# A change to a kernel

A Trainium2 kernel in raw Bass. Each change is traced through the code before it is run; then its result is given, and at the end why.

## The inputs

From the reference program:

~~~python
kernel_name = 'mk_adaln_attn_ffn_d1_seqx_r8_3a2bba'
~~~

The reference program's inputs, by name, type and shape:

~~~text
x: float32 [4, 256, 256]
fside_BxSxS_0: float32 [4, 256, 256]
cond_512: float32 [4, 64]
L0_cond_w: float32 [256]
L0_cond_u: float32 [256]
L0_attn_key: float32 [2, 256, 256]
L0_attn_value: float32 [2, 256, 256]
L0_attn_Wqkv: float32 [768, 256]
L0_attn_bqkv: float32 [768]
L0_attn_Wproj: float32 [256, 256]
L0_attn_bproj: float32 [256]
L0_cond2_w: float32 [256]
L0_cond2_u: float32 [256]
L0_ffn_gate_w: float32 [64, 256]
L0_ffn_gate_bias: float32 [64]
L0_ffn_w1: float32 [64, 64, 256]
L0_ffn_w2: float32 [64, 256, 64]
L0_ffn_shared_up: float32 [256, 256]
L0_ffn_shared_down: float32 [256, 256]
~~~

## The kernel

This version passes the check below. Parts that the changes do not touch are left out, as marked.

~~~python
from contextlib import ExitStack
import concourse.bass as bass
from concourse import mybir
P = 128
B, S, C = 4, 256, 256
TOK = B * S
KC = C // P
H, HD = 16, 16
HB = H // KC
QT = S // P
E, I = 64, 64
G, GT, TOPK = 8, 4, 6
EG = E // G
TILES = E * I // P
SHARED = 256 // P
NT = TILES + SHARED
UNITS = 2 * NT
RT = 2 * QT
LAG = 10
ENTRY = 4
GAP = 1
ALONE = 12
TD = 64
ROLE = 4
STACK = ROLE * HD
MAXROW = 96
HT = 512
SCALE = float(HD) ** 0.5
SLOTS = 3
RING = 4
HEAD = NT + RING
PRING = 8
BIG = 1.0e30
NONE = -3.0e38
F32 = mybir.dt.float32
F32R = mybir.dt.float32r
I32 = mybir.dt.int32
ALU = mybir.AluOpType
ACT = mybir.ActivationFunctionType
AX_X = mybir.AxisListType.X
V_W1, V_U1, V_W2, V_U2, V_BQ, V_BK, V_BP = (KC * n for n in range(7))
NVEC = 7 * KC
def bass_adaln_attn_ffn(nc, xT, fT, cond, vecs, w_in, w_out, gate_w, bv, gate_bias, tiles, out):
    gates = nc.dram_tensor("gates", (NT, 2, TOK), F32, kind="Internal").ap()
    with ExitStack() as ctx:
        def sb(name, shape, dt=F32):
            return ctx.enter_context(nc.sbuf_tensor(name, shape, dt))
        def sem(name):
            return ctx.enter_context(nc.semaphore(name))
        ps = ctx.enter_context(nc.psum_tensor("ps", [P, 8, 512], F32))
        x_sb = sb("x_sb", [P, KC, TOK])
        f_sb = sb("f_sb", [P, KC, TOK])
        vec = sb("vec", [P, NVEC])
        wi = sb("wi", [P, KC, 3 * C])
        wo = sb("wo", [P, KC, C])
        gw = sb("gw", [P, KC, E])
        bvb = sb("bvb", [P, C])
        gbb = sb("gbb", [P, E])
        ident = sb("ident", [P, P])
        tsum = sb("tsum", [P, B])
        tex = sb("tex", [P, B])
        tden = sb("tden", [P, B])
        tf = sb("tf", [P, B])
        thalf = sb("thalf", [P, B])
        cfac = sb("cfac", [P, B])
        dexp = sb("dexp", [P, 2 * KC])
        dbase = sb("dbase", [P, 2 * KC])
        decay = ps[:, 5, 0:2 * KC * B].rearrange("p (n b) -> p n b", b=B)
        clip = sb("clip", [P, 4, KC, S])
        gkv = clip[:, 0:2]
# ... lines 71 to 83 left out
        k_st = sb("k_st", [P, SLOTS, HB, S], F32R)
# ... lines 85 to 126 left out
        raw = clip[:].rearrange("p k c s -> p k (c s)")
        spread = ex[:].rearrange("p k c s -> p k (c s)")
        t_hi = sb("t_hi", [P, RING, 2 * C], F32R)
        t_lo = sb("t_lo", [P, RING, 2 * C], F32R)
        relu, sq, act = (scan[:, 2 * n:2 * n + 2].rearrange("p k c s -> p k (c s)") for n in range(3))
        act_hi, act_lo = (x[:].rearrange("p k c s -> p k (c s)") for x in (qk_hi, qk_lo))
        res = f_sb[:].rearrange("p c (k s) -> p c k s", k=2)
        ld_f = [sem(f"ld_f{b}") for b in range(B)]
        ld_x = [sem(f"ld_x{b}") for b in range(B)]
        ld_vec, ld_w, ld_gate = sem("ld_vec"), sem("ld_w"), sem("ld_gate")
        fill_ready, ld_fill = sem("fill_ready"), sem("ld_fill")
        ld_stack = [sem(f"ld_stack{n}") for n in range(SLOTS)]
        ld_rows = [sem(f"ld_rows{n}") for n in range(SLOTS)]
        ld_raw = [sem(f"ld_raw{i}") for i in range(RING)]
        ld_spread = [sem(f"ld_spread{i}") for i in range(RING)]
        st_ones, st_gates = sem("st_ones"), sem("st_gates")
        st_out = sem("st_out")
        pool_const, dve_const, ident_ready = sem("pool_const"), sem("dve_const"), sem("ident_ready")
        minus_ready, rest_ready = sem("minus_ready"), sem("rest_ready")
        tsum_ready, setup_exp, setup_step, decay_ready = sem("tsum_ready"), sem("setup_exp"), sem("setup_step"), sem("decay_ready")
        clip_ready, ex_ready, pool_pre, esum_ready = sem("clip_ready"), sem("ex_ready"), sem("pool_pre"), sem("esum_ready")
        fwd_ready, bwd_ready, numden_ready, den_ready = sem("fwd_ready"), sem("bwd_ready"), sem("numden_ready"), sem("den_ready")
        ln1_ready, lnsum1_ready, rec1_ready, hid1_ready = sem("ln1_ready"), sem("lnsum1_ready"), sem("rec1_ready"), sem("hid1_ready")
        misc_full = [sem(f"misc_full{i}") for i in range(2)]
        misc_free = [sem(f"misc_free{i}") for i in range(2)]
        qk_hi_ready, qk_lo_ready, v_ready = sem("qk_hi_ready"), sem("qk_lo_ready"), sem("v_ready")
        s_ready, max_ready, nmax_hi_ready, nmax_lo_ready = sem("s_ready"), sem("max_ready"), sem("nmax_hi_ready"), sem("nmax_lo_ready")
        t_ready, prob_ready, pv_ready, o_raw_ready = sem("t_ready"), sem("prob_ready"), sem("pv_ready"), sem("o_raw_ready")
        rsum_ready, o_tok_ready, o_ch_ready, x1_ready = sem("rsum_ready"), sem("o_tok_ready"), sem("o_ch_ready"), sem("x1_ready")
        clip2_ready, ex2_ready, lne2_ready, lnsum2_ready, rec2_ready = sem("clip2_ready"), sem("ex2_ready"), sem("lne2_ready"), sem("lnsum2_ready"), sem("rec2_ready")
        hid2_ready, hid_hi_ready, hid_lo_ready = sem("hid2_ready"), sem("hid_hi_ready"), sem("hid_lo_ready")
        gex_ready, route, wful_ready, w_ch_ready = sem("gex_ready"), sem("route"), sem("wful_ready"), sem("w_ch_ready")
        t_hi_ready, t_lo_ready, h_ready, relu_ready = sem("t_hi_ready"), sem("t_lo_ready"), sem("h_ready"), sem("relu_ready")
        sq_ready, act_ready, act_hi_ready, act_lo_ready = sem("sq_ready"), sem("act_ready"), sem("act_hi_ready"), sem("act_lo_ready")
        down_done, res_ready = sem("down_done"), sem("res_ready")
        def slot(b, half):
            return (KC * b + half) % SLOTS
        def turn(b, half):
            return (KC * b + half) // SLOTS + 1
        def bank_s(n):
            return ps[:, n % 2 if n < H * (B - 1) else 0, :].rearrange("p (t k) -> p t k", t=QT)
        def bank_t(n):
            return ps[:, 2 + n % 2 if n < H * (B - 1) - HB else 2, :].rearrange("p (t q) -> p t q", t=QT)
        def bank_o():
            return ps[:, 4, 0:S]
        jobs = [("q", 0), ("k", 0), ("v", 0)]
        for b in range(2):
# ... lines 174 to 180 left out
        job_no = {job: n for n, job in enumerate(jobs)}
        def job_bank(job):
            return ps[:, 6 + job_no[job] % 2, :]
        def job_begin(eng, job):
            n = job_no[job]
            if n >= 2:
                eng.wait_ge(misc_free[n % 2], n // 2)
        def job_sem(job):
            return misc_full[job_no[job] % 2]
        def job_wait(eng, job):
            n = job_no[job]
            eng.wait_ge(misc_full[n % 2], n // 2 + 1)
        def job_free(job):
            return misc_free[job_no[job] % 2]
        ROUTE_STEPS = 42
        def bank_h(k):
            return ps[:, k, :]
        def bank_acc(oc, half):
            return ps[:, ((3, 5), (2, 4))[half][oc], :]
        def unit_bank(n):
            return n % 2 if n >= ALONE else 1
        def unit_at(s):
            n = s - ENTRY if s < ENTRY + SHARED else s - ENTRY - GAP
            return n if n >= 0 and (s < ENTRY + SHARED or n >= SHARED) else None
        def head_slot(n):
            early = H + HB <= n < 2 * H
            return H + HB + LAG + (n - H - HB) // 2 if early else n + LAG
        def shifted_at(g):
            return [n for n in range(H * B) if head_slot(n) == g]
        def values_at(g):
            return [n // 4 for n in range(3, H * B, 4) if head_slot(n) + 1 == g]
        def tail_slot(b):
            return head_slot(H * b + H - 1) + 2
        def tok(b):
            return slice(b * S, (b + 1) * S)
        block = ctx.enter_context(nc.Block())
        @block.sync
        def _(sp):
            def load_f(b):
                sp.dma_start(f_sb[:, :, tok(b)], fT[:, :, tok(b)]).then_inc(ld_f[b], 16)
            def load_x(b):
                sp.dma_start(x_sb[:, :, tok(b)], xT[:, :, tok(b)]).then_inc(ld_x[b], 16)
            sp.dma_start(vec[:], vecs).then_inc(ld_vec, 16)
            sp.dma_start(cond_sb[:], cond.partition_broadcast(P)).then_inc(ld_vec, 16)
            load_f(0)
            load_x(0)
            sp.dma_start(wi[:], w_in).then_inc(ld_w, 16)
            load_f(1)
            load_x(1)
            sp.dma_start(bvb[:], bv.partition_broadcast(P)).then_inc(ld_w, 16)
            sp.wait_ge(fill_ready, 2)
            for st, r0, r1 in ((q_st, STACK, MAXROW), (k_st, STACK, MAXROW), (k_st, MAXROW, MAXROW + 2)):
                sp.dma_start(st[r0:r1].rearrange("p n h s -> p (n h) s").bitcast(F32),
                             fill[r0:r1].unsqueeze(1).broadcast_to([r1 - r0, SLOTS * HB, S])).then_inc(ld_fill, 16)
            def load_raw(t, k):
                sp.dma_start(raw[:, k], tiles[t]).then_inc(ld_raw[k], 16)
            def load_spread(half, t, k):
                sp.dma_start(spread[:, k], gates[t, :, half * HT:(half + 1) * HT].unsqueeze(1).broadcast_to([2, P // 2, HT])
                             ).then_inc(ld_spread[k], 16)
            def store_gates(half):
                sp.wait_ge(w_ch_ready, half + 1)
                sp.dma_start(gates[SHARED:NT, :, half * HT:(half + 1) * HT].rearrange("t r s -> (t r) s"),
                             w_ch[:]).then_inc(st_gates, 16)
                sp.wait_ge(st_gates, 16 * (half + 1))
            def next_raw(n, t, k):
                sp.wait_ge(t_lo_ready, n - RING + 1)
                load_raw(t, k)
            def next_spread(n, half, t, k):
                sp.wait_ge(act_ready, n - RING + 1)
                load_spread(half, t, k)
            def load_unit(n, half, t, k):
                next_raw(n, t, k)
                next_spread(n, half, t, k)
            def load_stack(b, half):
                n = slot(b, half)
                if turn(b, half) > 1:
                    sp.wait_ge(t_ready, HB * (KC * b + half - SLOTS + 1))
                for w in range(2):
                    for m, (part, ready) in enumerate(((qk_hi, qk_hi_ready), (qk_lo, qk_lo_ready))):
                        sp.wait_ge(ready, 4 * b + 2 * w + half + 1)
                        for role in ((m, m + 2), (2 * m, 2 * m + 1))[w]:
                            sp.dma_start((q_st, k_st)[w][role * HD:(role + 1) * HD, n].bitcast(F32),
                                         part[:, w, half].bitcast(F32)).then_inc(ld_stack[n], 16)
            def load_rows(b, half):
                for n, (src, ready) in enumerate(((nmax_hi, nmax_hi_ready), (nmax_lo, nmax_lo_ready))):
                    sp.wait_ge(ready, KC * b + half + 1)
                    dst = q_st[MAXROW + n:MAXROW + n + 1, slot(b, half)]
                    sp.dma_start(dst.rearrange("p h (t q) -> p (h t) q", t=QT).bitcast(F32),
                                 src[:, half, :].bitcast(F32)).then_inc(ld_rows[slot(b, half)], 16)
            load_stack(0, 0)
            load_stack(0, 1)
            load_f(2)
            load_x(2)
            sp.dma_start(wo[:], w_out).then_inc(ld_w, 16)
            load_f(3)
            load_x(3)
            sp.dma_start(gw[:], gate_w).then_inc(ld_gate, 16)
            sp.dma_start(gbb[:], gate_bias.partition_broadcast(P)).then_inc(ld_gate, 16)
            sp.dma_start(gates[0:SHARED].rearrange("t r (c s) -> (t r c) s", s=S),
                         fill[MAXROW:MAXROW + 2 * SHARED * B]).then_inc(st_ones, 16)
            for b in range(B - 1):
                load_rows(b, 0)
                load_stack(b + 1, 0)
                if b == B - 2:
                    sp.wait_ge(ex_ready, 4 * B)
                    sp.wait_ge(esum_ready, 4 * B)
# ... lines 287 to 322 left out
            for half in range(2):
                for oc in range(KC):
                    sp.wait_ge(res_ready, 2 * half + oc + 1)
                    sp.dma_start(out[:, oc, half * HT:(half + 1) * HT], res[:, oc, half, :]).then_inc(st_out, 16)
            sp.wait_ge(st_out, 16 * 2 * KC)
        @block.gpsimd
        def _(pool):
# ... lines 330 to 334 left out
            def products(b):
                f = f_sb[:, :, tok(b)]
                pool.wait_ge(ld_f[b], 16)
                if b > 0:
                    pool.wait_ge(bwd_ready, 8 * b)
                pool.wait_ge(ex_ready, 4 * b + 2)
                g.tensor_tensor(ekv[:], ex[:, 0], f, ALU.mult).then_inc(pool_pre, 1)
                for n in range(2):
                    pool.wait_ge(ex_ready, 4 * b + 3 + n)
                    g.tensor_tensor(gk[:, n], gk[:, n], ex[:, 0], ALU.subtract).then_inc(pool_pre, 1)
                    pool.wait_ge(pool_pre, 5 * b + 2 * n + 2)
                    g.tensor_tensor(gkv[:, n], gk[:, n], f, ALU.mult).then_inc(pool_pre, 1)
            def sums(b, n, which):
                pool.wait_ge(pool_pre, 5 * b + 2 * n + (3, 2)[which])
                pool.wait_ge(fwd_ready, 8 * b + 4 * n + (4, 2)[which])
                row = 2 * which + n
                g.tensor_tensor(scan[:, row], scan[:, row], (gkv, gk)[which][:, n], ALU.add).then_inc(esum_ready, 1)
            def add_logs1(b):
                pool.wait_ge(ln1_ready, 2 * (b + 1))
                g.tensor_tensor(den1[:], den1[:], ex[:, 3], ALU.add).then_inc(lnsum1_ready, 1)
            def add_logs2(b):
                pool.wait_ge(lne2_ready, 2 * (b + 1))
                g.tensor_tensor(den2[:, b % 3], den2[:, b % 3], ex2[:], ALU.add).then_inc(lnsum2_ready, 1)
            def split_hidden(b):
                pool.wait_ge(hid_hi_ready, b + 1)
                g.tensor_tensor(hid_lo[:, :, tok(b)], hid2[:], hid_hi[:, :, tok(b)].bitcast(F32),
                                ALU.subtract).then_inc(hid_lo_ready, 1)
# ... lines 362 to 381 left out
            def square(n, k):
                if not isinstance(n, int) or n >= 2:
                    pool.wait_ge(act_ready, n - 1)
                pool.wait_ge(relu_ready, n + 1)
                g.tensor_tensor(sq[:, k], relu[:, k], relu[:, k], ALU.mult).then_inc(sq_ready, 1)
# ... lines 387 to 398 left out
        def _(sc):
            a = nc.scalar
            a.preload_act_table_set("natural_log_exp_and_others")
            sc.wait_ge(ld_vec, 32)
            for n, v in enumerate((V_W1, V_W2)):
                a.activation(dexp[:, n * KC:(n + 1) * KC], vec[:, v:v + KC], ACT.Exp).then_inc(setup_exp, 1)
            sc.wait_ge(setup_exp, 2)
            a.activation(dbase[:], dexp[:], ACT.Exp, scale=-1.0).then_inc(setup_exp, 1)
            sc.wait_ge(tsum_ready, 1)
            a.activation(tex[:], tsum[:], ACT.Exp, scale=-1.0).then_inc(setup_exp, 1)
            def exponentials(b, first, last):
                if b > 0 and first == 0:
                    sc.wait_ge(esum_ready, 4 * b)
                    sc.wait_ge(bwd_ready, 8 * b)
                    sc.wait_ge(lnsum1_ready, b)
                for i in range(first, last):
                    n = (0, 3, 1, 2)[i]
                    sc.wait_ge(clip_ready, 6 * b + (1, 2, 4, 6)[i])
                    a.activation(ex[:, n], clip[:, n], ACT.Exp, scale=1.0 if n < 3 else -1.0).then_inc(ex_ready, 1)
                if last == 4:
                    sc.wait_ge(ex_ready, 4 * b + 2)
                    a.activation(ex[:, 3], ex[:, 3], ACT.Ln, bias=1.0).then_inc(ln1_ready, 1)
            def log_den(b):
                sc.wait_ge(den_ready, 2 * b + 1)
                a.activation(den1[:], den1[:], ACT.Ln).then_inc(ln1_ready, 1)
            def reciprocal1(b):
                sc.wait_ge(lnsum1_ready, b + 1)
                a.activation(den1[:], den1[:], ACT.Exp, scale=-1.0).then_inc(rec1_ready, 1)
            def evacuate_qk(b, w):
                if b > 0:
                    for half in range(KC):
                        sc.wait_ge(ld_stack[slot(b - 1, half)], 128 * turn(b - 1, half))
                job = ("qk"[w], b)
                job_wait(sc, job)
                for t in range(KC):
                    u = (V_BQ, V_BK)[w] + t
                    a.activation(qk_hi[:, w, t], job_bank(job)[:, t * S:(t + 1) * S], ACT.Identity,
                                 bias=vec[:, u:u + 1]).then_inc(qk_hi_ready, 1)
            def evacuate_rest(b, w):
                job = ("qk"[w], b)
                sc.wait_ge(rest_ready, 2 * (b - 1) + w + 1)
                for t in range(KC):
                    u = (V_BQ, V_BK)[w] + t
                    a.activation(qk_lo[:, w, t], job_bank(job)[:, t * S:(t + 1) * S], ACT.Identity,
                                 bias=vec[:, u:u + 1]).then_inc(qk_lo_ready, 1)
                sc.wait_ge(qk_lo_ready, 4 * b + 2 * w + 2)
                sc.sem_inc(job_free(job), 1)
            def evacuate_v(b):
                job = ("v", b)
                if b == 0:
                    sc.wait_ge(dve_const, 1)
                if b > 1:
                    sc.wait_ge(pv_ready, 4 * (b - 1))
                job_wait(sc, job)
                for t in range(QT):
                    src = job_bank(job)[:, t * C:(t + 1) * C].rearrange("p (h d) -> p h d", d=HD)
                    a.activation(v_aug[:, b % 2, t, :, 0:HD], src, ACT.Copy).then_inc(v_ready, 1)
                sc.wait_ge(v_ready, QT * (b + 1))
                sc.sem_inc(job_free(job), 1)
            def negate_max(b, half):
                job = ("m", b, half)
                job_wait(sc, job)
                if b > 0:
                    sc.wait_ge(ld_rows[slot(b - 1, half)], 32 * turn(b - 1, half))
                a.activation(nmax_hi[:, half], job_bank(job)[0:H, 0:P], ACT.Copy, scale=-1.0).then_inc(nmax_hi_ready, 1)
            def probabilities(b, first, last):
                for h in range(first, last):
                    n = H * b + h
                    sc.wait_ge(t_ready, n + 1)
                    if n >= PRING:
                        sc.wait_ge(pv_ready, (n - PRING) // 4 + 1)
                    a.activation(prob[:, n % PRING], bank_t(n), ACT.Exp, scale=SCALE).then_inc(prob_ready, 1)
            def evacuate_o(b, grp):
                sc.wait_ge(pv_ready, 4 * b + grp + 1)
                if b > 0:
                    n = job_no[("ot", b - 1, 1)]
                    sc.wait_ge(misc_full[n % 2], n // 2 + 1)
                a.activation(o_raw[:, grp], bank_o(), ACT.Copy).then_inc(o_raw_ready, 1)
            def evacuate_o_ch(b):
                job_wait(sc, ("oc", b))
                if b > 0:
                    n = job_no[("proj", b - 1)]
                    sc.wait_ge(misc_full[n % 2], n // 2 + 1)
                a.activation(o_ch[:], job_bank(("oc", b)).rearrange("p (t q) -> p t q", t=KC), ACT.Copy).then_inc(o_ch_ready, 1)
                sc.wait_ge(o_ch_ready, b + 1)
                sc.sem_inc(job_free(("oc", b)), 1)
            def second_exp(b):
                sc.wait_ge(clip2_ready, b + 1)
                a.activation(ex2[:], ex2[:], ACT.Exp, scale=-1.0).then_inc(ex2_ready, 1)
                sc.wait_ge(den_ready, 2 * b + 2)
                a.activation(den2[:, b % 3], den2[:, b % 3], ACT.Ln).then_inc(lne2_ready, 1)
                sc.wait_ge(ex2_ready, b + 1)
                a.activation(ex2[:], ex2[:], ACT.Ln, bias=1.0).then_inc(lne2_ready, 1)
            def second_rec(b):
                sc.wait_ge(lnsum2_ready, b + 1)
                a.activation(den2[:, b % 3], den2[:, b % 3], ACT.Exp, scale=-1.0).then_inc(rec2_ready, 1)
            def round_hidden(b):
                sc.wait_ge(hid2_ready, b + 1)
                a.activation(hid_hi[:, :, tok(b)], hid2[:], ACT.Copy).then_inc(hid_hi_ready, 1)
            def gate_exp(b):
                job = ("gate", b)
                job_wait(sc, job)
                if b == 2:
                    sc.wait_ge(route, ROUTE_STEPS)
                a.activation(gex[:, b % 2 * QT:(b % 2 + 1) * QT],
                             job_bank(job)[:, 0:QT * E].rearrange("p (t e) -> p t e", t=QT), ACT.Exp,
                             scale=-1.0).then_inc(gex_ready, 1)
                sc.wait_ge(gex_ready, b + 1)
                sc.sem_inc(job_free(job), 1)
            def evacuate_w(half):
                job_wait(sc, ("wt", half))
                if half > 0:
                    sc.wait_ge(st_gates, 16)
                a.activation(w_ch[:], job_bank(("wt", half))[0:E, :], ACT.Copy).then_inc(w_ch_ready, 1)
                sc.wait_ge(w_ch_ready, half + 1)
                sc.sem_inc(job_free(("wt", half)), 1)
            def split_hi(n, k, turns):
                sc.wait_ge(ld_raw[k], 16 * turns)
                if not isinstance(n, int) or n >= RING:
                    sc.wait_ge(down_done, n - RING + 1)
                a.activation(t_hi[:, k], raw[:, k], ACT.Copy).then_inc(t_hi_ready, 1)
            def rectify(n, k):
                sc.wait_ge(h_ready, n + 1)
                if isinstance(n, int) and n == 0:
                    sc.wait_ge(numden_ready, 4 * B)
                if not isinstance(n, int) or n >= 2:
                    sc.wait_ge(sq_ready, n - 1)
                bank = unit_bank(n) if isinstance(n, int) else k
                a.activation(relu[:, k], bank_h(bank), ACT.Relu).then_inc(relu_ready, 1)
            def round_act(n, k):
                sc.wait_ge(act_ready, n + 1)
                if isinstance(n, int) and n == 0:
                    for half in range(KC):
                        sc.wait_ge(ld_stack[slot(B - 1, half)], 128 * turn(B - 1, half))
                if not isinstance(n, int) or n >= 2:
                    sc.wait_ge(down_done, n - 1)
                a.activation(act_hi[:, k], act[:, k], ACT.Copy).then_inc(act_hi_ready, 1)
# ... lines 536 to 631 left out
        def _(dve):
            v = nc.vector
            TT = v.tensor_tensor
            v.memset(fill[0:MAXROW], 0.0).then_inc(fill_ready, 1)
            v.memset(fill[MAXROW:P], 1.0).then_inc(fill_ready, 1)
            v.memset(v_aug[:, :, :, :, HD:32], 1.0).then_inc(dve_const, 1)
            v.memset(gsum[:, :, G:G + 4], NONE).then_inc(dve_const, 1)
            def clips(b):
# ... lines 640 to 646 left out
                dve.wait_ge(ld_x[b], 16)
                v.tensor_scalar(clip[:, 3], x_sb[:, :, tok(b)], -41.0, None, ALU.max).then_inc(clip_ready, 1)
                for n, u in enumerate((V_U1, V_U2)):
                    for c in range(KC):
                        v.tensor_scalar(clip[:, 1 + n, c], f[:, c], vec[:, u + c:u + c + 1], 30.0,
                                        ALU.add, ALU.min).then_inc(clip_ready, 1)
            dve.wait_ge(ld_vec, 32)
            v.tensor_reduce(tsum[:], cond_sb[:], AX_X, ALU.add).then_inc(tsum_ready, 1)
            dve.wait_ge(setup_exp, 4)
            v.tensor_scalar(tden[:], tex[:], 1.0, None, ALU.add).then_inc(setup_step, 1)
            dve.wait_ge(setup_step, 1)
            v.reciprocal(tf[:], tden[:]).then_inc(setup_step, 1)
            dve.wait_ge(setup_step, 2)
            v.tensor_scalar(thalf[:], tf[:], 0.5, 0.5, ALU.mult, ALU.add).then_inc(setup_step, 1)
            v.tensor_scalar(cfac[:], tf[:], 0.2, 0.8, ALU.mult, ALU.add).then_inc(setup_step, 1)
            dve.wait_ge(setup_step, 4)
            for n in range(2 * KC):
                v.tensor_scalar(decay[:, n], thalf[:], dbase[:, n:n + 1], None, ALU.mult).then_inc(decay_ready, 1)
            clips(0)
            def scans(b, n, which, back):
                if not back:
                    if b == 0 and n == 0 and which == 1:
                        dve.wait_ge(decay_ready, 2 * KC)
                    if b > 0:
                        dve.wait_ge(numden_ready, 4 * (b - 1) + 2 * n + 2 - which)
                    if which == 1:
                        dve.wait_ge(ex_ready, 4 * b + 1)
                    else:
                        dve.wait_ge(pool_pre, 5 * b + 1)
                for c in range(KC):
                    src = (ekv[:, c], ex[:, 0, c])[which]
                    dst = scan[:, 4 * back + 2 * which + n, c]
                    if back:
                        src, dst = src[:, ::-1], dst[:, ::-1]
                    v.tensor_tensor_scan(dst, decay[:, n * KC + c, b:b + 1].broadcast_to([P, S]), src, 0.0,
                                         ALU.mult, ALU.add).then_inc((fwd_ready, bwd_ready)[back], 1)
            def num_den(b, n, which):
                if n == 0 and b > 0:
                    dve.wait_ge(hid1_ready, b)
                if n == 1 and b > 2:
                    dve.wait_ge(hid2_ready, b - 2)
                dst = ((num1[:], num2[:, b % 3]), (den1[:], den2[:, b % 3]))[which][n]
                dve.wait_ge(esum_ready, 4 * b + 2 * n + 2 - which)
                dve.wait_ge(bwd_ready, 8 * b + 4 * n + (4, 2)[which])
                row = 2 * which + n
                TT(dst, scan[:, row], scan[:, 4 + row], ALU.add).then_inc(numden_ready, 1)
                if which == 1:
                    dve.wait_ge(numden_ready, 4 * b + 2 * n + 1)
                    v.tensor_scalar(dst, dst, 1e-8, None, ALU.max).then_inc(den_ready, 1)
            def first_sums(which):
                dve.wait_ge(pool_pre, (3, 2)[which])
                dve.wait_ge(fwd_ready, (4, 2)[which])
                row = 2 * which
                TT(scan[:, row], scan[:, row], (gkv, gk)[which][:, 0], ALU.add).then_inc(esum_ready, 1)
            def first_logs():
                dve.wait_ge(ln1_ready, 2)
                TT(den1[:], den1[:], ex[:, 3], ALU.add).then_inc(lnsum1_ready, 1)
            def hidden1(b):
                dve.wait_ge(rec1_ready, b + 1)
                dve.wait_ge(numden_ready, 4 * b + 2)
                if b > 0:
                    job_wait(dve, ("v", b - 1))
                v.scalar_tensor_tensor(hid1[:], num1[:], cfac[:, b:b + 1], den1[:], ALU.mult,
                                       ALU.mult).then_inc(hid1_ready, 1)
            def split_qk(b, w):
                u = (V_BQ, V_BK)[w]
                job = ("qk"[w], b)
                dve.wait_ge(qk_hi_ready, 4 * b + 2 * w + 2)
                for t in range(KC):
                    v.scalar_tensor_tensor(qk_lo[:, w, t], job_bank(job)[:, t * S:(t + 1) * S],
                                           vec[:, u + t:u + t + 1], qk_hi[:, w, t].bitcast(F32), ALU.add,
                                           ALU.subtract).then_inc(qk_lo_ready, 1)
                dve.wait_ge(qk_lo_ready, 4 * b + 2 * w + 2)
                dve.sem_inc(job_free(job), 1)
            def maximum(b, h):
                n = H * b + h
                dve.wait_ge(s_ready, n + 1)
                if b > 1 and h == 0:
                    n2 = job_no[("m", b - 2, 1)]
                    dve.wait_ge(misc_full[n2 % 2], n2 // 2 + 1)
                v.tensor_reduce(mx[:, b % 2, h], bank_s(n), AX_X, ALU.max).then_inc(max_ready, 1)
            def low_max(b, half):
                job = ("m", b, half)
                dve.wait_ge(nmax_hi_ready, KC * b + half + 1)
                v.scalar_tensor_tensor(nmax_lo[:, half], job_bank(job)[0:H, 0:P], -1.0, nmax_hi[:, half].bitcast(F32),
                                       ALU.mult, ALU.subtract).then_inc(nmax_lo_ready, 1)
                dve.wait_ge(nmax_lo_ready, KC * b + half + 1)
                dve.sem_inc(job_free(job), 1)
            def normalise(b):
                for qt in range(QT):
                    job = ("ot", b, qt)
                    job_wait(dve, job)
                    src = job_bank(job).rearrange("p (h c) -> p h c", c=32)
                    if b > 0 and qt == 0:
                        n = job_no[("proj", b - 1)]
                        dve.wait_ge(misc_full[n % 2], n // 2 + 1)
                    v.reciprocal(rsum[:, qt], src[:, :, HD]).then_inc(rsum_ready, 1)
                    dve.wait_ge(rsum_ready, QT * b + qt + 1)
                    TT(o_tok[:, qt], src[:, :, 0:HD], rsum[:, qt].unsqueeze(2).broadcast_to([P, H, HD]),
                       ALU.mult).then_inc(o_tok_ready, 1)
                    dve.wait_ge(o_tok_ready, QT * b + qt + 1)
                    dve.sem_inc(job_free(job), 1)
            def residual(b):
                job = ("proj", b)
                job_wait(dve, job)
                for c in range(KC):
                    v.scalar_tensor_tensor(x1[:, c, tok(b)], job_bank(job)[:, c * S:(c + 1) * S],
                                           vec[:, V_BP + c:V_BP + c + 1], x_sb[:, c, tok(b)], ALU.add,
                                           ALU.add).then_inc(x1_ready, 1)
                dve.wait_ge(x1_ready, KC * (b + 1))
                dve.sem_inc(job_free(job), 1)
                if b > 0:
                    dve.wait_ge(lnsum2_ready, b)
                v.tensor_scalar(ex2[:], x1[:, :, tok(b)], -41.0, None, ALU.max).then_inc(clip2_ready, 1)
            def hidden2(b):
                dve.wait_ge(rec2_ready, b + 1)
                dve.wait_ge(numden_ready, 4 * b + 4)
                if b == 0:
                    dve.wait_ge(ld_fill, 48)
                    dve.wait_ge(st_ones, 16)
                if b > 0:
                    dve.wait_ge(hid_hi_ready, b)
                    dve.wait_ge(hid_lo_ready, b)
                    n = job_no[("gate", b - 1)]
                    dve.wait_ge(misc_full[n % 2], n // 2 + 1)
                v.scalar_tensor_tensor(hid2[:], num2[:, b % 3], cfac[:, b:b + 1], den2[:, b % 3], ALU.mult,
                                       ALU.mult).then_inc(hid2_ready, 1)
            def router(half):
                count = [half * ROUTE_STEPS]
                def step(ins):
                    ins.then_inc(route, 1)
                    count[0] += 1
                def settled():
                    dve.wait_ge(route, count[0])
# ... lines 781 to 861 left out
            def split_lo(n, k):
                dve.wait_ge(t_hi_ready, n + 1)
                TT(t_lo[:, k], raw[:, k], t_hi[:, k].bitcast(F32), ALU.subtract).then_inc(t_lo_ready, 1)
            scans(0, 0, 1, 0)
            scans(0, 0, 1, 1)
# ... lines 867 to 876 left out
            split_qk(0, 0)
            scans(0, 1, 0, 0)
            split_qk(0, 1)
            scans(0, 1, 0, 1)
            num_den(0, 1, 1)
            num_den(0, 1, 0)
            clips(1)
            scans(1, 0, 1, 0)
            scans(1, 0, 1, 1)
            scans(1, 0, 0, 0)
            scans(1, 0, 0, 1)
            num_den(1, 0, 1)
            for g in range(H * (B - 1)):
                b, s = g // H, g % H
                maximum(b, s)
                if s == 0:
                    if b > 0:
                        low_max(b - 1, 1)
                    num_den(b + 1, 0, 0)
                if s == 1:
                    hidden1(b + 1)
                if s == 2:
                    scans(b + 1, 1, 1, 0)
                if s == 3:
                    scans(b + 1, 1, 1, 1)
# ... lines 902 to 922 left out
                    if s == 14:
                        scans(b + 2, 0, 0, 1)
                for c in range(2):
                    t = g - tail_slot(c)
                    if t == 1:
                        normalise(c)
                    if t == 4:
                        residual(c)
                    if t == 7:
                        hidden2(c)
            def gated(n, k, s, turns):
                dve.wait_ge(sq_ready, n + 1)
                dve.wait_ge(ld_spread[s], 16 * turns)
                if not isinstance(n, int) or n >= 2:
                    dve.wait_ge(act_hi_ready, n - 1)
                    dve.wait_ge(act_lo_ready, n - 1)
                TT(act[:, k], sq[:, k], spread[:, s], ALU.mult).then_inc(act_ready, 1)
            def low_act(n, k):
                dve.wait_ge(act_hi_ready, n + 1)
                TT(act_lo[:, k], act[:, k], act_hi[:, k].bitcast(F32), ALU.subtract).then_inc(act_lo_ready, 1)
            def result(half):
                dve.wait_ge(down_done, (half + 1) * NT)
                for oc in range(KC):
                    TT(res[:, oc, half], bank_acc(oc, half), x1[:, oc, half * HT:(half + 1) * HT],
                       ALU.add).then_inc(res_ready, 1)
            route_now = router(0)
            for s in range(HEAD + ENTRY + GAP):
# ... lines 950 to 966 left out
                for c in range(2, B):
# ... lines 968 to 972 left out
                    if t == 3 and c == B - 1:
                        dve.wait_ge(lne2_ready, 2 * B)
                        TT(den2[:, c % 3], den2[:, c % 3], ex2[:], ALU.add).then_inc(lnsum2_ready, 1)
                    if t == 4:
                        hidden2(c)
# ... lines 978 to 991 left out
            def loop(first, units):
                with dve.Fori(0, units // RING) as i:
                    for k in range(RING):
                        n = RING * i + first + k
                        low_act(n - 1, (first + k + 1) % 2)
                        gated(n, (first + k) % 2, (first + k) % RING, i + (first + k) // RING + 1)
                        split_lo(n + 2, (first + k + 2) % RING)
# ... lines 999 to 1005 left out
        def _(pe):
            mm = nc.tensor.matmul
            def project(b, name):
                pe.wait_ge(hid1_ready, b + 1)
                job = (name, b)
                job_begin(pe, job)
                w = "qkv".index(name) * C
                for t in range(KC):
                    for c in range(KC):
                        weights, tokens = wi[:, c, w + t * P:w + (t + 1) * P], hid1[:, c, :]
                        if name == "v":
                            weights, tokens = hid1[:, c, t * P:(t + 1) * P], wi[:, c, w:w + C]
                        last = mm(job_bank(job)[:, t * S:(t + 1) * S], weights, tokens,
                                  start=(c == 0 and t == 0), stop=(c == KC - 1 and name != "v"), skip_group_check=True)
                    if name == "v":
                        last = mm(job_bank(job)[:, t * S:(t + 1) * S], k_st[MAXROW:MAXROW + 1, 0, 0, 0:P].bitcast(F32),
                                  bvb[MAXROW:MAXROW + 1, :], start=False, stop=True, skip_group_check=True)
                last.then_inc(job_sem(job), 1)
            def subtract_high(b, w):
                job = ("qk"[w], b)
                pe.wait_ge(qk_hi_ready, 4 * b + 2 * w + 2)
                for t in range(KC):
                    last = mm(job_bank(job)[:, t * S:(t + 1) * S], minus[:], qk_hi[:, w, t], start=False, stop=True,
                              skip_group_check=True)
                last.then_inc(rest_ready, 1)
            def scores(b, h):
                n = H * b + h
                if h % HB == 0:
                    pe.wait_ge(ld_stack[slot(b, h // HB)], 128 * turn(b, h // HB))
                if n >= 2:
                    pe.wait_ge(max_ready, n if n > H * (B - 1) else n - 1)
                for qt in range(QT):
                    last = mm(bank_s(n)[:, qt], q_st[0:MAXROW, slot(b, h // HB), h % HB, qt * P:(qt + 1) * P],
                              k_st[0:MAXROW, slot(b, h // HB), h % HB, :], start=True, stop=True)
                last.then_inc(s_ready, 1)
            def turn_max(b, half):
                job = ("m", b, half)
                job_begin(pe, job)
                pe.wait_ge(max_ready, H * b + HB * (half + 1))
                nc.tensor.transpose(job_bank(job)[0:H, 0:P],
                                    mx[:, b % 2, half * HB:(half + 1) * HB].rearrange("p h t -> p (h t)"),
                                    ident[:]).then_inc(job_sem(job), 1)
            def shifted_scores(b, h):
                n = H * b + h
                if h % HB == 0:
                    pe.wait_ge(ld_rows[slot(b, h // HB)], 32 * turn(b, h // HB))
                if n >= 2:
                    pe.wait_ge(prob_ready, n if n > H * (B - 1) - HB else n - 1)
                for kt in range(QT):
                    last = mm(bank_t(n)[:, kt], k_st[0:MAXROW + 2, slot(b, h // HB), h % HB, kt * P:(kt + 1) * P],
                              q_st[0:MAXROW + 2, slot(b, h // HB), h % HB, :], start=True, stop=True)
                last.then_inc(t_ready, 1)
            def values(b, grp):
                if 4 * b + grp > 0:
                    pe.wait_ge(o_raw_ready, 4 * b + grp)
                pe.wait_ge(v_ready, QT * (b + 1))
                pe.wait_ge(prob_ready, H * b + 4 * grp + 4)
                for kt in range(QT):
                    for j in range(4):
                        h = 4 * grp + j
                        last = mm(bank_o()[32 * j:32 * j + 32, :], v_aug[:, b % 2, kt, h, :],
                                  prob[:, (H * b + h) % PRING, kt, :], start=(kt == 0), stop=(kt == QT - 1))
                last.then_inc(pv_ready, 1)
            def turn_out(b):
                pe.wait_ge(o_raw_ready, 4 * (b + 1))
                for qt in range(QT):
                    job = ("ot", b, qt)
                    job_begin(pe, job)
                    for grp in range(4):
                        last = nc.tensor.transpose(job_bank(job)[:, grp * P:(grp + 1) * P],
                                                   o_raw[:, grp, qt * P:(qt + 1) * P], ident[:])
                    last.then_inc(job_sem(job), 1)
            def turn_normalised(b):
                job = ("oc", b)
                job_begin(pe, job)
                pe.wait_ge(o_tok_ready, QT * (b + 1))
                for c in range(KC):
                    for qt in range(QT):
                        last = nc.tensor.transpose(job_bank(job)[:, c * S + qt * P:c * S + (qt + 1) * P],
                                                   o_tok[:, qt, c * HB:(c + 1) * HB].rearrange("p h d -> p (h d)"), ident[:])
                last.then_inc(job_sem(job), 1)
            def project_out(b):
                job = ("proj", b)
                job_begin(pe, job)
                pe.wait_ge(o_ch_ready, b + 1)
                pe.wait_ge(ld_w, 48)
                for t in range(KC):
                    for c in range(KC):
                        last = mm(job_bank(job)[:, t * S:(t + 1) * S], wo[:, c, t * P:(t + 1) * P], o_ch[:, c, :],
                                  start=(c == 0), stop=(c == KC - 1))
                last.then_inc(job_sem(job), 1)
            def gate(b):
                job = ("gate", b)
                job_begin(pe, job)
                pe.wait_ge(ld_gate, 32)
                pe.wait_ge(hid2_ready, b + 1)
                for t in range(QT):
                    for c in range(KC):
                        last = mm(job_bank(job)[:, t * E:(t + 1) * E], hid2[:, c, t * P:(t + 1) * P], gw[:, c, :],
                                  start=(c == 0), stop=(c == KC - 1))
                last.then_inc(job_sem(job), 1)
            def turn_weights(half):
                job = ("wt", half)
                job_begin(pe, job)
                pe.wait_ge(wful_ready, half + 1)
                for t in range(RT):
                    last = nc.tensor.transpose(job_bank(job)[0:E, t * P:(t + 1) * P], wful[:, t], ident[:])
                last.then_inc(job_sem(job), 1)
            pe.wait_ge(ld_w, 32)
            for name in "qk":
                project(0, name)
            pe.wait_ge(ident_ready, 1)
            pe.wait_ge(minus_ready, 1)
            pe.wait_ge(dve_const, 1)
            pe.wait_ge(ld_fill, 48)
            project(0, "v")
            def up(n, half, k, s):
                pe.wait_ge(t_lo_ready, n + 1)
                bank = unit_bank(n) if isinstance(n, int) else k
                if not isinstance(n, int) or n > ALONE + 1:
                    pe.wait_ge(relu_ready, n - 1)
                elif n == 0:
                    pe.wait_ge(max_ready, H * (B - 1))
                elif n == ALONE:
                    pe.wait_ge(max_ready, H * B)
                else:
                    pe.wait_ge(relu_ready, min(n, ALONE))
                for c in range(KC):
                    w_hi, w_lo = (w[:, s, c * P:(c + 1) * P] for w in (t_hi, t_lo))
                    x_hi, x_lo = (x[:, c, half * HT:(half + 1) * HT] for x in (hid_hi, hid_lo))
                    mm(bank_h(bank), w_hi, x_hi, start=(c == 0), stop=False)
                    mm(bank_h(bank), w_hi, x_lo, start=False, stop=False)
                    last = mm(bank_h(bank), w_lo, x_hi, start=False, stop=(c == KC - 1))
                last.then_inc(h_ready, 1)
            def down(n, half, k, s, first=False, final=False):
                pe.wait_ge(act_lo_ready, n + 1)
                for oc in range(KC):
                    w_hi, w_lo = (w[:, s, C + oc * P:C + (oc + 1) * P] for w in (t_hi, t_lo))
                    acc = bank_acc(oc, half)
                    mm(acc, w_hi, act_hi[:, k], start=first, stop=False, skip_group_check=True)
                    mm(acc, w_hi, act_lo[:, k], start=False, stop=False, skip_group_check=True)
                    last = mm(acc, w_lo, act_hi[:, k], start=False, stop=final, skip_group_check=True)
                last.then_inc(down_done, 1)
            scores(0, 0)
            scores(0, 1)
# ... lines 1151 to 1237 left out
def kernel(**inputs):
    import numpy as np
    import concourse.bacc as bacc
    from concourse.bass_utils import run_bass_kernel_spmd
    def arr(name):
        return np.asarray(inputs[name])
    def chunks(a):
        return np.ascontiguousarray(a.reshape(KC, P, -1).transpose(1, 0, 2))
    x, f = arr("x"), arr("fside_BxSxS_0")
    wqkv = arr("L0_attn_Wqkv").reshape(KC, HB, 3, HD, C)
    bqkv = arr("L0_attn_bqkv").reshape(KC, HB, 3, HD)
    wqkv = np.concatenate([wqkv[:, :, 0:2].transpose(2, 0, 3, 1, 4).reshape(2 * C, C), wqkv[:, :, 2].reshape(C, C)])
    bqkv = np.concatenate([bqkv[:, :, 0:2].transpose(2, 0, 3, 1).reshape(2, C), bqkv[:, :, 2].reshape(1, C)])
    cols = [arr("L0_cond_w"), arr("L0_cond_u"), arr("L0_cond2_w"), arr("L0_cond2_u"), bqkv[0], bqkv[1],
            arr("L0_attn_bproj")]
    up = np.concatenate([arr("L0_ffn_shared_up"), arr("L0_ffn_w1").reshape(E * I, C)])
    down = np.concatenate([arr("L0_ffn_shared_down").T, arr("L0_ffn_w2").transpose(0, 2, 1).reshape(E * I, C)])
    up = up.reshape(NT, P, KC, P).transpose(0, 3, 2, 1).reshape(NT, P, C)
    arrays = {
        "xT": chunks(x.reshape(TOK, C).T),
        "fT": chunks(f.reshape(TOK, C).T),
        "cond": arr("cond_512"),
        "vecs": np.concatenate([v.reshape(KC, P).T for v in cols], axis=1),
        "w_in": chunks(wqkv.T),
        "w_out": chunks(arr("L0_attn_Wproj").T),
        "gate_w": chunks(arr("L0_ffn_gate_w").T),
        "bv": bqkv[2],
        "gate_bias": arr("L0_ffn_gate_bias"),
        "tiles": np.concatenate([up, down.reshape(NT, P, C)], axis=2),
    }
    arrays = {f"in_{n}": np.ascontiguousarray(a) for n, a in arrays.items()}
    nc = bacc.Bacc("TRN2", target_bir_lowering=False, num_devices=1)
    args = [nc.dram_tensor(n, a.shape, mybir.dt.from_np(a.dtype), kind="ExternalInput").ap() for n, a in arrays.items()]
    out = nc.dram_tensor("out", (P, KC, TOK), F32, kind="ExternalOutput").ap()
    bass_adaln_attn_ffn(nc, *args, out)
    r = run_bass_kernel_spmd(nc, [arrays], core_ids=[0])
    y = r.results[0]["out"]
    return np.ascontiguousarray(y.transpose(2, 1, 0).reshape(B, S, C))
~~~

## The check

Each version is built for the chip and then run in the instruction-level simulator with its race detector on. The run must end, and the outputs must be finite and agree with the reference within bounds. A version can fail by a data race, a semaphore race, a deadlock, NaN or inf, wrong values, a read of memory that it has not written, or a refusal by the build. The simulator fills memory that was never written with NaN and refuses most reads of bytes that still belong to an earlier tile.

## Change 1, to the kernel above

~~~diff
--- before.py
+++ after.py
@@ -38,9 +38,9 @@
 ALU = mybir.AluOpType
 ACT = mybir.ActivationFunctionType
 AX_X = mybir.AxisListType.X
-V_W1, V_U1, V_W2, V_U2, V_BQ, V_BK, V_BP = (KC * n for n in range(7))
-NVEC = 7 * KC
-def bass_adaln_attn_ffn(nc, xT, fT, cond, vecs, w_in, w_out, gate_w, bv, gate_bias, tiles, out):
+V_W1, V_U1, V_W2, V_U2, V_BQ, V_BK, V_BP, V_BV = (KC * n for n in range(8))
+NVEC = 8 * KC
+def bass_adaln_attn_ffn(nc, xT, fT, cond, vecs, w_in, w_out, gate_w, gate_bias, tiles, out):
     gates = nc.dram_tensor("gates", (NT, 2, TOK), F32, kind="Internal").ap()
     with ExitStack() as ctx:
         def sb(name, shape, dt=F32):
@@ -54,7 +54,7 @@
         wi = sb("wi", [P, KC, 3 * C])
         wo = sb("wo", [P, KC, C])
         gw = sb("gw", [P, KC, E])
-        bvb = sb("bvb", [P, C])
+        bias = sb("bias", [P, KC])
         gbb = sb("gbb", [P, E])
         ident = sb("ident", [P, P])
         tsum = sb("tsum", [P, B])
@@ -142,6 +142,7 @@
         st_ones, st_gates = sem("st_ones"), sem("st_gates")
         st_out = sem("st_out")
         pool_const, dve_const, ident_ready = sem("pool_const"), sem("dve_const"), sem("ident_ready")
+        bias_ready, bias_sum = sem("bias_ready"), sem("bias_sum")
         minus_ready, rest_ready = sem("minus_ready"), sem("rest_ready")
         tsum_ready, setup_exp, setup_step, decay_ready = sem("tsum_ready"), sem("setup_exp"), sem("setup_step"), sem("decay_ready")
         clip_ready, ex_ready, pool_pre, esum_ready = sem("clip_ready"), sem("ex_ready"), sem("pool_pre"), sem("esum_ready")
@@ -227,7 +228,7 @@
             sp.dma_start(wi[:], w_in).then_inc(ld_w, 16)
             load_f(1)
             load_x(1)
-            sp.dma_start(bvb[:], bv.partition_broadcast(P)).then_inc(ld_w, 16)
+            sp.dma_start(wo[:], w_out).then_inc(ld_w, 16)
             sp.wait_ge(fill_ready, 2)
             for st, r0, r1 in ((q_st, STACK, MAXROW), (k_st, STACK, MAXROW), (k_st, MAXROW, MAXROW + 2)):
                 sp.dma_start(st[r0:r1].rearrange("p n h s -> p (n h) s").bitcast(F32),
@@ -235,8 +236,10 @@
             def load_raw(t, k):
                 sp.dma_start(raw[:, k], tiles[t]).then_inc(ld_raw[k], 16)
             def load_spread(half, t, k):
-                sp.dma_start(spread[:, k], gates[t, :, half * HT:(half + 1) * HT].unsqueeze(1).broadcast_to([2, P // 2, HT])
-                             ).then_inc(ld_spread[k], 16)
+                for r in range(2):
+                    sp.dma_start(spread[r * (P // 2):(r + 1) * (P // 2), k],
+                                 gates[t, r, half * HT:(half + 1) * HT].unsqueeze(0).broadcast_to([P // 2, HT])
+                                 ).then_inc(ld_spread[k], 16)
             def store_gates(half):
                 sp.wait_ge(w_ch_ready, half + 1)
                 sp.dma_start(gates[SHARED:NT, :, half * HT:(half + 1) * HT].rearrange("t r s -> (t r) s"),
@@ -271,7 +274,6 @@
             load_stack(0, 1)
             load_f(2)
             load_x(2)
-            sp.dma_start(wo[:], w_out).then_inc(ld_w, 16)
             load_f(3)
             load_x(3)
             sp.dma_start(gw[:], gate_w).then_inc(ld_gate, 16)
@@ -749,9 +751,13 @@
             def residual(b):
                 job = ("proj", b)
                 job_wait(dve, job)
+                if b == 0:
+                    dve.wait_ge(bias_ready, 1)
+                    TT(bias[:], ps[:, 4, S:S + KC], vec[:, V_BP:V_BP + KC], ALU.add).then_inc(bias_sum, 1)
+                    dve.wait_ge(bias_sum, 1)
                 for c in range(KC):
                     v.scalar_tensor_tensor(x1[:, c, tok(b)], job_bank(job)[:, c * S:(c + 1) * S],
-                                           vec[:, V_BP + c:V_BP + c + 1], x_sb[:, c, tok(b)], ALU.add,
+                                           bias[:, c:c + 1], x_sb[:, c, tok(b)], ALU.add,
                                            ALU.add).then_inc(x1_ready, 1)
                 dve.wait_ge(x1_ready, KC * (b + 1))
                 dve.sem_inc(job_free(job), 1)
@@ -932,7 +938,7 @@
                         hidden2(c)
             def gated(n, k, s, turns):
                 dve.wait_ge(sq_ready, n + 1)
-                dve.wait_ge(ld_spread[s], 16 * turns)
+                dve.wait_ge(ld_spread[s], 32 * turns)
                 if not isinstance(n, int) or n >= 2:
                     dve.wait_ge(act_hi_ready, n - 1)
                     dve.wait_ge(act_lo_ready, n - 1)
@@ -1016,10 +1022,7 @@
                         if name == "v":
                             weights, tokens = hid1[:, c, t * P:(t + 1) * P], wi[:, c, w:w + C]
                         last = mm(job_bank(job)[:, t * S:(t + 1) * S], weights, tokens,
-                                  start=(c == 0 and t == 0), stop=(c == KC - 1 and name != "v"), skip_group_check=True)
-                    if name == "v":
-                        last = mm(job_bank(job)[:, t * S:(t + 1) * S], k_st[MAXROW:MAXROW + 1, 0, 0, 0:P].bitcast(F32),
-                                  bvb[MAXROW:MAXROW + 1, :], start=False, stop=True, skip_group_check=True)
+                                  start=(c == 0 and t == 0), stop=(c == KC - 1), skip_group_check=True)
                 last.then_inc(job_sem(job), 1)
             def subtract_high(b, w):
                 job = ("qk"[w], b)
@@ -1088,7 +1091,6 @@
                 job = ("proj", b)
                 job_begin(pe, job)
                 pe.wait_ge(o_ch_ready, b + 1)
-                pe.wait_ge(ld_w, 48)
                 for t in range(KC):
                     for c in range(KC):
                         last = mm(job_bank(job)[:, t * S:(t + 1) * S], wo[:, c, t * P:(t + 1) * P], o_ch[:, c, :],
@@ -1111,7 +1113,7 @@
                 for t in range(RT):
                     last = nc.tensor.transpose(job_bank(job)[0:E, t * P:(t + 1) * P], wful[:, t], ident[:])
                 last.then_inc(job_sem(job), 1)
-            pe.wait_ge(ld_w, 32)
+            pe.wait_ge(ld_w, 16)
             for name in "qk":
                 project(0, name)
             pe.wait_ge(ident_ready, 1)
@@ -1119,6 +1121,14 @@
             pe.wait_ge(dve_const, 1)
             pe.wait_ge(ld_fill, 48)
             project(0, "v")
+            def project_bias():
+                pe.wait_ge(ld_w, 32)
+                for t in range(KC):
+                    for c in range(KC):
+                        last = mm(ps[:, 4, S + t:S + t + 1], wo[:, c, t * P:(t + 1) * P], vec[:, V_BV + c:V_BV + c + 1],
+                                  start=(c == 0 and t == 0), stop=(c == KC - 1), skip_group_check=True)
+                last.then_inc(bias_ready, 1)
+            project_bias()
             def up(n, half, k, s):
                 pe.wait_ge(t_lo_ready, n + 1)
                 bank = unit_bank(n) if isinstance(n, int) else k
@@ -1249,7 +1259,7 @@
     wqkv = np.concatenate([wqkv[:, :, 0:2].transpose(2, 0, 3, 1, 4).reshape(2 * C, C), wqkv[:, :, 2].reshape(C, C)])
     bqkv = np.concatenate([bqkv[:, :, 0:2].transpose(2, 0, 3, 1).reshape(2, C), bqkv[:, :, 2].reshape(1, C)])
     cols = [arr("L0_cond_w"), arr("L0_cond_u"), arr("L0_cond2_w"), arr("L0_cond2_u"), bqkv[0], bqkv[1],
-            arr("L0_attn_bproj")]
+            arr("L0_attn_bproj"), bqkv[2]]
     up = np.concatenate([arr("L0_ffn_shared_up"), arr("L0_ffn_w1").reshape(E * I, C)])
     down = np.concatenate([arr("L0_ffn_shared_down").T, arr("L0_ffn_w2").transpose(0, 2, 1).reshape(E * I, C)])
     up = up.reshape(NT, P, KC, P).transpose(0, 3, 2, 1).reshape(NT, P, C)
@@ -1261,7 +1271,6 @@
         "w_in": chunks(wqkv.T),
         "w_out": chunks(arr("L0_attn_Wproj").T),
         "gate_w": chunks(arr("L0_ffn_gate_w").T),
-        "bv": bqkv[2],
         "gate_bias": arr("L0_ffn_gate_bias"),
         "tiles": np.concatenate([up, down.reshape(NT, P, C)], axis=2),
     }
~~~

### Trace

1. The diff, in order.
- `V_BV` is an eighth vector, `NVEC` becomes 16, and `bv` leaves the arguments.
- `bvb` [P, 256] becomes `bias` [P, 2]; new semaphores `bias_ready` and `bias_sum`.
- On sync, the `bvb` load goes and the load of `wo` moves up into its place, still on `ld_w`; the later `wo` load goes.
- `load_spread` becomes two DMAs, one per 64 partitions, so 32 per load; `gated` waits `32 * turns`.
- `residual(0)` on the Vector engine adds `ps[:, 4, S:S + KC]` to `V_BP` into `bias`, which replaces the `vec` column as the scalar.
- `project` loses the bias matmul for "v"; `project_out` loses `wait_ge(ld_w, 48)`; PE's first wait drops from `ld_w` 32 to 16.
- `project_bias` on PE waits `ld_w` 32 and writes columns 256 and 257 of bank 4.
- Host: `bqkv[2]` joins `cols`; "bv" leaves `arrays`.

2. Host side and arithmetic. `cols` has eight vectors of 256, each giving [128, 2], so `vecs` is [128, 16], equal to `NVEC`. The arrays then run xT, fT, cond, vecs, w_in, w_out, gate_w, gate_bias, tiles, matching the new argument order. The v bias is constant per channel and the probabilities are divided by their sum, so it comes out of attention unchanged and may pass through the projection as Wproj·bv. `bqkv[2]` keeps the channel order of the "v" rows that `w_in` uses, and `wo[:, c, t*P:...]` with `vec[:, V_BV + c]` contracts over chunk c like `project_out`. The algebra closes.

3. The projection of "v" after the removal. For t=0, c=0 `start` is true and clears the bits of the bank; t=0, c=1 accumulates; t=1, c=0 has `start` false on columns whose bits are clear, so it overwrites; t=1, c=1 accumulates. `stop` is now at c=1 for all names. The deleted matmul's inputs, `k_st` and `bvb`, have no other reader in this function, and `wait_ge(ld_fill, 48)` stays. Closed.

4. `project_bias` on the bits. Four matmuls of one moving column: (t0,c0) starts and clears bank 4, (t0,c1) adds, (t1,c0) overwrites column 257, (t1,c1) adds. Operands are fp32 SBUF with 128 partitions, and the output is [128, 1] fp32. `vec` was loaded under `ld_vec`; PE has no printed wait on it, but PE waits `hid1_ready` in `project`, and `hidden1` follows `dve.wait_ge(ld_vec, 32)` on the Vector engine. `wo` is covered by `ld_w` 32, which is both DMAs in full. Closed for the data written here.

5. `load_spread`. A slot's turn now adds 2 × 16 = 32, and `gated` waits 32, 64 and so on. Do two turns of one slot overlap? `next_spread` waits `act_ready >= n - RING + 1`, so unit n-4 in that slot has passed its wait before the next load. First trips with k = 0..3 are on separate semaphores. The wait takes the full total of both DMAs. Row r covers partitions 64r to 64r+63, as the old broadcast did. Closed; the callers in the omitted sync lines are not judged.

6. `ld_w`. Who increments it now? Sync issues `sp.dma_start(wi[:], w_in).then_inc(ld_w, 16)`, then `load_f(1)`, `load_x(1)`, then `sp.dma_start(wo[:], w_out).then_inc(ld_w, 16)`. Between the two there is no `wait_ge` on sync at all; the next one is `sp.wait_ge(fill_ready, 2)`, after both. So both DMAs can be in flight together, and the total goes to 32.
PE waits `pe.wait_ge(ld_w, 16)` and then `project(0, "q")` reads `wi`. Can 16 be met by something other than `wi`'s 16? Each of these 128-partition loads is spread over 16 engines, and each engine posts its own +1. An engine that is done with `wi` and goes on to `wo` may post its second increment while another has not posted its first: 15 engines from `wi` plus one from `wo` gives 16 with one engine's 8 partitions of `wi` unwritten. The Trainium skill's DMA page states exactly this: with two DMAs in flight on one semaphore, a wait for the first's count can pass before the first has fully landed, and completion is not FIFO per issuing engine.

7. Does anything else order `wi` before that read? PE then waits `hid1_ready >= 1` in `project`. That chain comes from `ld_vec`, `ld_f[0]`, `ld_x[0]` and the scans; none of its printed waits touches `wi`. It makes a late `wi` unlikely in time but orders nothing.
Before the change the wait was 32, the sum of `wi` and `bvb`. The third increment, `wo`, was issued only after `load_stack(0, 0)`, which waits `qk_hi_ready`, itself after PE passed its 32. So 32 could then be met in only one way. The move of `wo` ahead of that chain takes away the separation, and the threshold was lowered to a prefix. The finding: a wait that different increments can meet.

8. Bank 4 at the read in `residual(0)`. `TT(bias[:], ps[:, 4, S:S + KC], ...)` waits `bias_ready`, so the written data is ordered, and one input is in PSUM, which is legal. Later `values` matmuls with `start=(kt == 0)` clear bits, not data, and write columns 0:256, so 256 and 257 survive. What of engines on the same bank?
`tail_slot(0)` is `head_slot(15) + 2` = 27, so `residual(0)` is at g = 31. `values_at` gives values(1, 0) from n = 19: `head_slot(19) + 1` = 30. So at about the same slot PE writes bank 4 for batch 1, and ScalarE reads it in `evacuate_o(1, 0)`. `job_wait(dve, ("proj", 0))` and `bias_ready` do not cover the ScalarE read. `values(1, 0)` waits `o_raw_ready`, `v_ready` and `prob_ready`, none of which comes after the bias read. The PE loop order is left out, but no printed wait on either side holds the ScalarE read and the bias read apart, and the PSUM page counts any two engines on one bank and quadrant as a collision whatever the columns. A bank conflict is therefore possible, and is later in the run.

9. `bias` itself. `TT(...).then_inc(bias_sum, 1)` then `dve.wait_ge(bias_sum, 1)` before the scalar read, which covers the same-engine read-after-write that the DRAIN does not. Later batches read it after b = 0 in program order. `project_out`'s dropped wait on `wo` is covered because PE passed `ld_w` 32 in `project_bias` earlier. No deadlock is seen: `project_bias` waits only for DMAs already issued.

10. Weighing. The wait on `ld_w` 16 comes at the start of PE's program and is ambiguous on every schedule, because the second increment is never held behind it. The bank 4 meeting is a second fault and comes well into batch 1. The values would likely be correct where `wi` has landed in time. The forecast is a semaphore race at `pe.wait_ge(ld_w, 16)`, with the bank conflict as the next candidate.

Verdict before the run: it fails with a semaphore race (chance of passing: 9 in 100).

### Result

The version failed with a semaphore race.

~~~text
SemaphoreRace: PE (I-2800) waits for semaphore $109 ld_w >= 16, which can be met by SP (I-56) (incremented it to 16) and also by SP (I-59) (incremented it to 32): on hardware the wait may pass after either.
~~~

## Trying a fix

Step 6 found this fault: $109 is `ld_w`, I-56 the `wi` load and I-59 the `wo` load, and PE's wait for 16 can be met by increments of either. A semaphore of its own for `wo` keeps the early load. Step 8's meeting on bank 4 is mended too.

~~~diff
--- before.py
+++ after.py
@@ -134,5 +134,5 @@
         ld_f = [sem(f"ld_f{b}") for b in range(B)]
         ld_x = [sem(f"ld_x{b}") for b in range(B)]
-        ld_vec, ld_w, ld_gate = sem("ld_vec"), sem("ld_w"), sem("ld_gate")
+        ld_vec, ld_w, ld_wo, ld_gate = sem("ld_vec"), sem("ld_w"), sem("ld_wo"), sem("ld_gate")
         fill_ready, ld_fill = sem("fill_ready"), sem("ld_fill")
         ld_stack = [sem(f"ld_stack{n}") for n in range(SLOTS)]
@@ -229,5 +229,5 @@
             load_f(1)
             load_x(1)
-            sp.dma_start(wo[:], w_out).then_inc(ld_w, 16)
+            sp.dma_start(wo[:], w_out).then_inc(ld_wo, 16)
             sp.wait_ge(fill_ready, 2)
             for st, r0, r1 in ((q_st, STACK, MAXROW), (k_st, STACK, MAXROW), (k_st, MAXROW, MAXROW + 2)):
@@ -752,8 +752,4 @@
                 job = ("proj", b)
                 job_wait(dve, job)
-                if b == 0:
-                    dve.wait_ge(bias_ready, 1)
-                    TT(bias[:], ps[:, 4, S:S + KC], vec[:, V_BP:V_BP + KC], ALU.add).then_inc(bias_sum, 1)
-                    dve.wait_ge(bias_sum, 1)
                 for c in range(KC):
                     v.scalar_tensor_tensor(x1[:, c, tok(b)], job_bank(job)[:, c * S:(c + 1) * S],
@@ -893,4 +889,7 @@
             scans(1, 0, 0, 1)
             num_den(1, 0, 1)
+            dve.wait_ge(bias_ready, 1)
+            TT(bias[:], ps[:, 4, S:S + KC], vec[:, V_BP:V_BP + KC], ALU.add).then_inc(bias_sum, 1)
+            dve.wait_ge(bias_sum, 1)
             for g in range(H * (B - 1)):
                 b, s = g // H, g % H
@@ -1123,5 +1122,5 @@
             project(0, "v")
             def project_bias():
-                pe.wait_ge(ld_w, 32)
+                pe.wait_ge(ld_wo, 16)
                 for t in range(KC):
                     for c in range(KC):
~~~

`ld_w` and `ld_wo` now each get one DMA's 16, so neither wait is ambiguous. The bias read ends before `maximum(0, 0)`, and `max_ready` leads through the row loads and `prob_ready` to the first `values`, so bank 4 is free by then. The new Vector wait should not deadlock: `project_bias` precedes `scores(0, 0)`, which `maximum` needs anyway. One more semaphore fits. The risk left is a user of bank 4 or `ld_w` in left-out lines. Chance of passing: 88 in 100.

The patched version passed the check.

The run confirms that the race is gone and that no deadlock or wrong value came in; the patched version was not run on a chip. The patch cures the fault: `wo` still loads early, and each wait has one source. The moved bias read was never tested alone, so its need is not proven. It also orders more than the semaphore race needed: the Vector engine waits for `bias_sum` before the `maximum` loop, though `residual(0)` is the first reader of `bias`.

## Why change 1 failed

A wait for at least a count is safe from an increment it did not count when that increment is ordered after the wait, or after the increments that it counted. The increment of `wo` was ordered after neither. The Trainium skill's DMA page gives the mechanism. Before the change, the `qk_hi_ready` wait in `load_stack(0, 0)` held `wo` back. A chip could be harmed by stale `wi` partitions; the `hid1_ready` wait likely hides it in time (not run).

The trace in hindsight. The forecast was right, and by the reported cause. Steps 6 and 7 decided it: no wait stands between the two DMAs, and `hid1_ready` does not order `wi`.

Step 8 rests partly on the left-out PE loop. Its slots recount: `tail_slot(0)` is 27, so `residual(0)` is at 31; `values(1, 0)` is at 30. The runs do not settle that bank 4 conflict, because the first stopped at the semaphore race and the patched version moves the read ahead of the `maximum` loop.

To carry over. When a wait on a shared semaphore asks for less than its total, as after a change that moves a DMA earlier or lowers the wait, check that every increment the wait does not count is ordered after the wait, or after the increments that it counts; otherwise the count does not prove that the first load landed.
